# Layer-norm and quantised-activation transposes: hi/lo halves packed into one tensor, transposed by DMA two tiles at a time, with the feed-forward transposes moved from TensorE to the SP queue

A Trainium2 kernel in raw Bass, reviewed for correctness before it was run.

## The reference

~~~python
import numpy as np
import jax
import jax.numpy as jnp
def _softmax(x, axis=-1):
    return jax.nn.softmax(x, axis=axis)
def _gelu(x):
    return jax.nn.gelu(x, approximate=True)
def _silu(x):
    return jax.nn.silu(x)
def _sigmoid(x):
    return jax.nn.sigmoid(x)
def _layernorm(x, axis=-1, eps=1e-05):
    m = jnp.mean(x, axis=axis, keepdims=True)
    v = jnp.var(x, axis=axis, keepdims=True)
    return (x - m) / jnp.sqrt(v + eps)
def _scatter_add(tgt, idx, src, axis=0):
    return tgt.at[idx].add(src)
def _segment_sum(src, seg, n):
    return jax.ops.segment_sum(src, seg, n)
kernel_name = 'mk_flamingo_gated_d1_seqx_r2_012892'
def setup_inputs(seed: int=0):
    np.random.seed(seed)
    _w = jnp.asarray
    def _rec_inputs():
        import jax
        import jax.numpy as jnp
        _rk = jax.random.key(seed)
        x = -0.0003929 + 0.9999 * jax.random.normal(jax.random.fold_in(_rk, 1), (8, 1024, 512), jnp.float32)
        _lenS = 1024 - jax.random.randint(jax.random.fold_in(_rk, 7), (8,), 0, max(1, 1024 // 4) + 1, jnp.int32)
        _lenS2 = 64 - jax.random.randint(jax.random.fold_in(_rk, 8), (8,), 0, max(1, 64 // 4) + 1, jnp.int32)
        _ctx_512P = jax.random.normal(jax.random.fold_in(_rk, 11), (8, 16, 256), jnp.float32)
        _ctx_512c = jax.random.dirichlet(jax.random.fold_in(_rk, 511), 0.3 * jnp.ones((16,), jnp.float32), (8, 64))
        _ctx_512t = jnp.einsum('bsk,bkd->bsd', _ctx_512c, _ctx_512P)
        _ctx_512t = _ctx_512t * jax.lax.rsqrt(jnp.mean(jnp.square(_ctx_512t)) + 1e-12) * 0.953939
        ctx_512 = -1.39393e-06 + 0.999914 * (_ctx_512t + 0.3 * jax.random.normal(jax.random.fold_in(_rk, 611), (8, 64, 256), jnp.float32))
        _g = jax.random.normal(jax.random.fold_in(_rk, 9001), (2, 1), jnp.float32)
        _g = jnp.sign(_g) * jnp.maximum(jnp.abs(_g), 1.0) + (_g == 0) * 1.0
        g_xattn = _g[0]
        g_ffn = _g[1]
        return (x, ctx_512, g_xattn, g_ffn)
    x, ctx_512, g_xattn, g_ffn = _rec_inputs()
    def _L0_xattn_setup():
        import jax, jax.numpy as jnp
        import numpy as np
        HEADS = 16
        D_MODEL = 512
        IMG_MODEL = 256
        D_K = D_MODEL // HEADS
        key = jax.random.key(seed)
        ks = jax.random.split(key, 12)
        B, LQ, LKV = (8, 1024, 512)
        s_dm = 1.0 / np.sqrt(D_MODEL)
        s_im = 1.0 / np.sqrt(IMG_MODEL)
        return {'q': jax.random.normal(ks[0], (B, LQ, D_MODEL), jnp.float32), 'k': jax.random.normal(ks[1], (B, LKV, IMG_MODEL), jnp.float32), 'v': jax.random.normal(ks[2], (B, LKV, IMG_MODEL), jnp.float32), 'Wq': jax.random.normal(ks[3], (D_MODEL, D_MODEL), jnp.float32) * s_dm, 'bq': jnp.zeros((D_MODEL,), jnp.float32), 'Wk': jax.random.normal(ks[4], (IMG_MODEL, D_MODEL), jnp.float32) * s_im, 'bk': jnp.zeros((D_MODEL,), jnp.float32), 'Wv': jax.random.normal(ks[5], (IMG_MODEL, D_MODEL), jnp.float32) * s_im, 'bv': jnp.zeros((D_MODEL,), jnp.float32), 'Wo': jax.random.normal(ks[6], (D_MODEL, D_MODEL), jnp.float32) * s_dm, 'bo': jnp.zeros((D_MODEL,), jnp.float32)}
    _L0_xattn_all = _L0_xattn_setup()
    _L0_xattn_in = {k: v for k, v in _L0_xattn_all.items() if k in ('Wq', 'bq', 'Wk', 'bk', 'Wv', 'bv', 'Wo', 'bo')}
    del _L0_xattn_all
    def _L0_ffn_setup():
        import jax, jax.numpy as jnp
        import numpy as np
        B, S, D_IN, D_OUT = (16, 2048, 512, 512)
        ACT_BITS = 8
        QB = float(2 ** (ACT_BITS - 1) - 1)
        key = jax.random.key(seed)
        k1, k2, k3 = jax.random.split(key, 3)
        x = jax.random.normal(k1, (B, S, D_IN), dtype=jnp.float32)
        ternary_weight = jax.random.randint(k2, (D_OUT, D_IN), 0, 3, dtype=jnp.int32)
        bias = jax.random.normal(k3, (D_OUT,), dtype=jnp.float32)
        act_scale = (jnp.max(jnp.abs(x)) / QB).astype(jnp.float32)
        return {'x': x, 'ternary_weight': ternary_weight, 'bias': bias, 'act_scale': act_scale}
    _L0_ffn_all = _L0_ffn_setup()
    _L0_ffn_in = {k: v for k, v in _L0_ffn_all.items() if k in ('ternary_weight', 'bias', 'act_scale')}
    del _L0_ffn_all
    return {'x': x, 'ctx_512': ctx_512, 'g_xattn': g_xattn, 'g_ffn': g_ffn, 'L0_xattn_Wq': _L0_xattn_in['Wq'], 'L0_xattn_bq': _L0_xattn_in['bq'], 'L0_xattn_Wk': _L0_xattn_in['Wk'], 'L0_xattn_bk': _L0_xattn_in['bk'], 'L0_xattn_Wv': _L0_xattn_in['Wv'], 'L0_xattn_bv': _L0_xattn_in['bv'], 'L0_xattn_Wo': _L0_xattn_in['Wo'], 'L0_xattn_bo': _L0_xattn_in['bo'], 'L0_ffn_ternary_weight': _L0_ffn_in['ternary_weight'], 'L0_ffn_bias': _L0_ffn_in['bias'], 'L0_ffn_act_scale': _L0_ffn_in['act_scale']}
def reference(x, ctx_512, g_xattn, g_ffn, L0_xattn_Wq, L0_xattn_bq, L0_xattn_Wk, L0_xattn_bk, L0_xattn_Wv, L0_xattn_bv, L0_xattn_Wo, L0_xattn_bo, L0_ffn_ternary_weight, L0_ffn_bias, L0_ffn_act_scale):
    import jax
    import jax.numpy as jnp
    def _L0_xattn_ref(q, k, v, Wq, bq, Wk, bk, Wv, bv, Wo, bo):
        import jax, jax.numpy as jnp
        import numpy as np
        HEADS = 16
        D_MODEL = 512
        IMG_MODEL = 256
        D_K = D_MODEL // HEADS
        B, LQ, _ = q.shape
        LKV = k.shape[1]
        qh = (q @ Wq + bq).reshape(B, LQ, HEADS, D_K).transpose(0, 2, 1, 3)
        kh = (k @ Wk + bk).reshape(B, LKV, HEADS, D_K).transpose(0, 2, 1, 3)
        vh = (v @ Wv + bv).reshape(B, LKV, HEADS, D_K).transpose(0, 2, 1, 3)
        scale = 1.0 / np.sqrt(D_K)
        scores = jnp.einsum('bhqd,bhkd->bhqk', qh, kh) * scale
        attn = jax.nn.softmax(scores, axis=-1)
        out = jnp.einsum('bhqk,bhkd->bhqd', attn, vh)
        concat = out.transpose(0, 2, 1, 3).reshape(B, LQ, D_MODEL)
        return concat @ Wo + bo
    def _L0_ffn_ref(x, ternary_weight, bias, act_scale):
        import jax, jax.numpy as jnp
        import numpy as np
        B, S, D_IN, D_OUT = (16, 2048, 512, 512)
        ACT_BITS = 8
        QB = float(2 ** (ACT_BITS - 1) - 1)
        scale = jnp.maximum(act_scale, 1e-05)
        x_int = jnp.clip(jnp.round(x / scale), -QB, QB)
        x_dq = jnp.nan_to_num(x_int * scale, nan=0.0, posinf=10000.0, neginf=-10000.0)
        w = ternary_weight.astype(jnp.float32) - 1.0
        return jnp.einsum('bsi,oi->bso', x_dq, w) + bias
    x = x + jnp.tanh(g_xattn[0]) * _L0_xattn_ref(_layernorm(x, axis=-1), ctx_512, ctx_512, L0_xattn_Wq, L0_xattn_bq, L0_xattn_Wk, L0_xattn_bk, L0_xattn_Wv, L0_xattn_bv, L0_xattn_Wo, L0_xattn_bo)
    x = x + jnp.tanh(g_ffn[0]) * _L0_ffn_ref(_layernorm(x, axis=-1), L0_ffn_ternary_weight, L0_ffn_bias, L0_ffn_act_scale)
    return x
_drawn_inputs = setup_inputs
def setup_inputs(seed=0):
    import zlib
    import numpy as np
    out = dict(_drawn_inputs(seed))
    spreads = {'L0_xattn_bq': (0.0, 0.339),
     'L0_xattn_bk': (0.0, 0.8),
     'L0_xattn_bv': (0.0, 0.1),
     'L0_xattn_bo': (0.0, 0.1)}
    factors = {}
    for name, (base, spread) in spreads.items():
        noise = np.random.default_rng([zlib.crc32(name.encode()), seed]).standard_normal(out[name].shape)
        drawn = base * np.exp(spread * noise) if base else spread * noise
        out[name] = jnp.asarray(drawn.astype(out[name].dtype))
    for name, factor in factors.items():
        out[name] = (out[name] * factor).astype(out[name].dtype)
    return out
~~~

## The kernel before

This version passed the check below.

Parts that the change does not touch are left out, as marked.

~~~python
from contextlib import ExitStack
import concourse.bass as bass
from concourse import mybir
P = 128
D = 512
HEADS = 16
DK = D // HEADS
B, L, KEYS, DI = 8, 1024, 64, 256
GT = 512
T = GT // P
G = B * L // GT
GPB = L // GT
C = D // P
HPC = P // DK
PAIRS = HEADS // 2
CI = DI // P
VW = 2 * DK + 2
WSCALE = 16.0
PSCALE_LN = 6 * 0.6931471805599453
SM_SCALE = float(DK) ** -0.5 / WSCALE
EPS = 1e-5
QB = 127.0
MAGIC = 12582912.0
FMAX = 3.0e38
# ... lines 25 to 28 left out
ALU = mybir.AluOpType
ACT = mybir.ActivationFunctionType
AX_X = mybir.AxisListType.X
LOOP_START, LOOP_END, LAST_STEP = 1, G - 3, G
def has(g):
    return not isinstance(g, int) or 0 <= g < G
def build(nc, x, ctx_in, g_x, g_f, wq, bq, wk, bk, wv, bv, wo, bo, wt, bias, act_scale, out):
    x_g = x.rearrange("b (g p t) d -> (b g) p t d", g=GPB, p=P)
    out_g = out.rearrange("b (g p t) d -> (b g) p t d", g=GPB, p=P)
    with ExitStack() as ctx:
        def sb(name, shape, dt):
            return ctx.enter_context(nc.sbuf_tensor(name, shape, dt))
        def sem(name):
            return ctx.enter_context(nc.semaphore(name))
        ps_score = ctx.enter_context(nc.psum_tensor("ps_score", [P, 2, 1024], F32))
        ps_proj = ctx.enter_context(nc.psum_tensor("ps_proj", [P, 2, 512], F32))
        ps_tr = ctx.enter_context(nc.psum_tensor("ps_tr", [P, 2, 512], F32))
        x_in = sb("x_in", [P, 2, T, D], F32)
        res = sb("res", [P, 2, T, D], F32)
        xn = sb("xn", [P, 2, D], F32)
        xn_hi = sb("xn_hi", [P, T, D], F16)
        xn_lo = sb("xn_lo", [P, T, D], F16)
        xnT_hi = sb("xnT_hi", [P, 2, C, GT], F16)
        xnT_lo = sb("xnT_lo", [P, 2, C, GT], F16)
        qT_hi = sb("qT_hi", [P, C, GT], F16)
        qT_lo = sb("qT_lo", [P, C, GT], F16)
        q_hilo = sb("q_hilo", [P, PAIRS, GT], F16)
        q_max = sb("q_max", [P, PAIRS, GT], F16)
        nmax = sb("nmax", [P, T, HEADS], BF16)
        nmaxT = sb("nmaxT", [HEADS, GT], F16)
# ... lines 59 to 61 left out
        rden = sb("rden", [P, T, HEADS], F32)
        att = sb("att", [P, T, D], F32)
        attT_hi = sb("attT_hi", [P, C, GT], F16)
        attT_lo = sb("attT_lo", [P, C, GT], F16)
        y = sb("y", [P, T, D], F32)
        yq = sb("yq", [P, T, D], BF16)
        yqT = sb("yqT", [P, C, GT], BF16)
        st1 = sb("st1", [P, T, 6], F32)
        mv1 = sb("mv1", [P, 4, T], F32)
        ve1 = sb("ve1", [P, T], F32)
        rstd1 = sb("rstd1", [P, 2, T], F32)
        nb1 = sb("nb1", [P, 2, T], F32)
        sum2 = sb("sum2", [P, T], F32)
# ... lines 75 to 109 left out
        ctx32 = p32[:, 0, :].rearrange("p (r n) -> p r n", r=C)
        kv32 = p32[:, 1, :].rearrange("p (a n) -> p a n", a=2)
        ctxT_hi = attT_hi[:, 0:CI, :]
        ctxT_lo = attT_hi[:, CI:C, :]
        wk_hi, wk_lo = attT_lo[:, 0:2, :], attT_lo[:, 2:4, :]
        wv_hi, wv_lo = yq[:, 0:2, :].bitcast(F16), yq[:, 2:4, :].bitcast(F16)
        wtb = yqT[:, :, :]
        v2_hi, v2_lo = (res[:, 1, i:i + 2, :].bitcast(F16).rearrange("p a (m n) -> p (a m) n", m=2)
                        for i in (0, 2))
        x_loaded = [sem("x_loaded0"), sem("x_loaded1")]
        res_loaded = [sem("res_loaded0"), sem("res_loaded1")]
        out_stored = [sem("out_stored0"), sem("out_stored1")]
        ctx_loaded, wk_loaded, wv_loaded, wq_loaded, wo_loaded, wt_loaded = (
# ... lines 123 to 125 left out
        zeroed, gates_ready, chain = sem("zeroed"), sem("gates_ready"), sem("chain")
        bq16_ready = sem("bq16_ready")
        wq_hi_ready, wq_ready, wo_hi_ready, wo_ready = (
            sem(n) for n in ("wq_hi_ready", "wq_ready", "wo_hi_ready", "wo_ready"))
        wk_hi_ready, wk_ready, wv_hi_ready, wv_ready = (
            sem(n) for n in ("wk_hi_ready", "wk_ready", "wv_hi_ready", "wv_ready"))
        v_moved, xn_seen = sem("v_moved"), sem("xn_seen")
        ctx_transposed, ctxT_hi_ready, ctxT_ready = (
            sem(n) for n in ("ctx_transposed", "ctxT_hi_ready", "ctxT_ready"))
        kv_projected, kv32_ready, kv_hi_ready, kv_split = (
            sem(n) for n in ("kv_projected", "kv32_ready", "kv_hi_ready", "kv_split"))
        wtb_ready, wt_transposed, wt_ready = (sem(n) for n in ("wtb_ready", "wt_transposed", "wt_ready"))
        biases_ready = sem("biases_ready")
# ... lines 139 to 150 left out
        att_transposed, attT_hi_ready, attT_ready = (
            sem(n) for n in ("att_transposed", "attT_hi_ready", "attT_ready"))
        res_biased, wo_done, x1_ready = sem("res_biased"), sem("wo_done"), sem("x1_ready")
        nmean2_done, sq2_done, ve2_done, rstd2_done, a2_done, ln2_done = (
            sem(n) for n in ("nmean2_done", "sq2_done", "ve2_done", "rstd2_done", "a2_done", "ln2_done"))
        y_ready, y_dve_ready, yq_ready = sem("y_ready"), sem("y_dve_ready"), sem("yq_ready")
        yq_transposed, yqT_ready = sem("yq_transposed"), sem("yqT_ready")
        x1_biased, ffn_done, out_ready = sem("x1_biased"), sem("ffn_done"), sem("out_ready")
        block = ctx.enter_context(nc.Block())
        def place_keys(b, copy):
            for dst, row, src in ((kb_hi, 0, kT_hi), (kb_hi, 64, kT_hi), (kb_lo, 0, kT_lo)):
                for j in range(HPC):
                    row_j = row + j % 2 * DK
                    copy(dst[row_j:row_j + DK, j // 2:PAIRS:2, j % 2 * KEYS:(j % 2 + 1) * KEYS],
                         src[j * DK:(j + 1) * DK, :, bass.ts(b, KEYS)]).then_inc(kb_ready, 1)
        def run_steps(engine, step):
            with engine.Fori(0, (LOOP_END - LOOP_START) // 2) as it:
# ... lines 168 to 172 left out
        def _(sp):
# ... lines 174 to 181 left out
            for dst, src in ((bq_c[:, :], bq),
# ... lines 183 to 186 left out
                             (bias_b[:, :], bias.rearrange("(a b) -> a b", a=1).partition_broadcast(P))):
                sp.dma_start(dst, src).then_inc(small_loaded, 16)
            sp.dma_start(wt32, wt.rearrange("(k p) n -> p k n", p=P)).then_inc(wt_loaded, 16)
            sp.dma_start(wo32, wo.rearrange("(k p) n -> p k n", p=P)).then_inc(wo_loaded, 16)
            for slot in range(2):
                sp.sem_inc(out_stored[slot], 16)
            sp.wait_ge(zeroed, 6)
            def transpose_xn(g, slot, t):
                sp.wait_ge(xn_split, T * g + t + 1)
                sp.sem_inc(xn_seen, 1)
                for dst, src in ((xnT_hi, xn_hi), (xnT_lo, xn_lo)):
                    sp.dma_start(dst[:, slot, :, t * P:(t + 1) * P], src[:, t, :], transpose=True).then_inc(xnT_ready, 16)
            def place_queries(s):
                for n in range(2):
                    sp.wait_ge(qT_ready, C * (s + 1) + 2 * n + 2)
                    if has(s):
                        sp.sem_inc(queries_seen, 1)
                        sp.wait_ge(scored, C * s + 2 * n + 2)
                    for dst, row, src in ((q_hilo, 0, qT_hi), (q_hilo, 64, qT_lo), (q_max, 0, qT_hi)):
                        for j in range(2):
                            sp.dma_start(dst[row:row + 64, 4 * n + j:4 * n + j + 3:2, :],
                                         src[64 * j:64 * j + 64, 2 * n:2 * n + 2, :]).then_inc(q_placed, 16)
            def place_values(b):
                for dst, row in ((vb_hi, 0), (vb_lo, KEYS)):
                    for h in range(2):
                        sp.dma_start(dst[h * KEYS:(h + 1) * KEYS, :, h * DK:(h + 1) * DK],
                                     v_all[row:row + KEYS, bass.ts(b, 1), :]
                                     .rearrange("p o (a e d) -> p (o a) e d", e=2, d=DK)[:, :, h, :]).then_inc(vb_ready, 16)
            def step(s, b, slot):
                last_of_batch = slot == 1 and has(s) and has(s + 1)
                if has(s + 3):
                    sp.wait_ge(xn_ready, T * (s + 2))
                    sp.dma_start(x_in[:, 1 - slot, :, :], x_g[s + 3]).then_inc(x_loaded[1 - slot], 16)
                if has(s):
                    sp.wait_ge(out_stored[slot], 16 * (b + 1))
                    sp.dma_start(res[:, slot, :, :], x_g[s]).then_inc(res_loaded[slot], 16)
                if has(s + 2):
                    for t in range(T):
                        transpose_xn(s + 2, slot, t)
                if has(s + 1):
                    place_queries(s)
                if has(s - 1):
                    sp.wait_ge(out_ready, T * s)
                    sp.dma_start(out_g[s - 1], res[:, 1 - slot, :, :]).then_inc(out_stored[1 - slot], 16)
                if last_of_batch:
                    sp.wait_ge(pv_done, T * (s + 1))
                    place_values(b + 1)
            for t in range(T):
                transpose_xn(0, 0, t)
            sp.wait_ge(xn_ready, T)
            sp.dma_start(x_in[:, 0, :, :], x_g[2]).then_inc(x_loaded[0], 16)
            sp.wait_ge(kv_split, C + B // 2)
            for half_n in range(2):
                for row, src in ((0, v2_hi), (KEYS, v2_lo)):
                    sp.dma_start(v_all[row:row + KEYS, half_n:B:2, :],
                                 src[half_n * KEYS:(half_n + 1) * KEYS, :, :]).then_inc(v_moved, 16)
            for t in range(T):
                transpose_xn(1, 1, t)
            place_queries(-1)
            sp.wait_ge(v_moved, 64)
            place_values(0)
            step(0, 0, 0)
            run_steps(sp, step)
            for slot in range(2):
                sp.wait_ge(out_stored[slot], 16 * (G // 2 + 1))
        @block.tensor
        def _(pe):
            def split_mm(dst, pairs, k0, k1):
                for n, (lhsT, rhs) in enumerate(pairs):
                    last = pe.matmul(dst, lhsT, rhs, start=k0 and n == 0, stop=k1 and n == len(pairs) - 1)
                return last
            def project_q(g, s, slot, c, ks=range(C)):
                if ks[0] > 0:
                    pass
                elif c >= 2:
                    pe.wait_ge(qT_ready, C * g + c - 1)
                elif has(s - 1):
                    pe.wait_ge(x1_ready, T * (s - 1) + c + 3)
                elif has(g - 1):
                    pe.wait_ge(qT_ready, C * (g - 1) + c + 3)
                if c == 0 and ks[0] == 0:
                    pe.wait_ge(xnT_ready, 32 * T * (g + 1))
                cs = slice(c * P, (c + 1) * P)
                for k in ks:
                    last = split_mm(ps_proj[:, c % 2, :],
                                    ((wq_hi[:, k, cs], xnT_hi[:, slot, k, :]),
                                     (wq_hi[:, k, cs], xnT_lo[:, slot, k, :]),
                                     (wq_lo[:, k, cs], xnT_hi[:, slot, k, :])), k == 0, k == C - 1)
                if ks[-1] == C - 1:
                    last.then_inc(q_projected, 1)
            def score_for_max(s, b, t):
                if t >= 2:
                    pe.wait_ge(max_ready, T * s + t - 1)
                elif has(s - 1):
                    pe.wait_ge(att_ready, 2 * (T * (s - 1) + t + 3))
                if t == 0:
                    pe.wait_ge(q_placed, 192 * (s + 1))
                    pe.wait_ge(kb_ready, 3 * HPC * (b + 1))
                for p in range(PAIRS):
                    last = pe.matmul(ps_score[:, t % 2, p * P:(p + 1) * P], q_hilo[:, p, t * P:(t + 1) * P],
                                     kb_hi[:, p, :], start=True, stop=True)
                last.then_inc(max_scored, 1)
            def transpose_max(s, half_n):
                if has(s - 1):
                    pe.wait_ge(attT_ready, T * (s - 1) + half_n + 3)
                pe.wait_ge(max_ready, T * s + 2 * half_n + 2)
                bank = ps_tr[:, half_n, 0:P].bitcast(BF16)
                for t in range(2):
                    last = pe.transpose(bank[0:HEADS, t * P:(t + 1) * P], nmax[:, 2 * half_n + t, :], identb[:, :])
                last.then_inc(max_transposed, 1)
            def score(s, c):
                if c >= 2:
# ... lines 299 to 302 left out
                for j in range(2):
# ... lines 304 to 306 left out
                    last = pe.matmul(dst, kb_lo[:, p, :], q_max[:, p, :], start=False, stop=True)
                last.then_inc(scored, 1)
            def apply_v(s, b, t):
                if t >= 2:
# ... lines 311 to 318 left out
                for p in range(PAIRS):
# ... lines 320 to 323 left out
                              skip_group_check=True)
                    last = pe.matmul(dst, pT_lo[:, p, ts], vb_hi[:, p, :], start=False, stop=True)
                last.then_inc(pv_done, 1)
            def transpose_att(s, t):
                if t >= 2:
                    pe.wait_ge(attT_ready, T * s + t - 1)
                elif has(s - 1):
                    pe.wait_ge(yqT_ready, 2 * (s - 1) + t + 1)
                else:
                    pe.wait_ge(maxT_ready, 2 * s + t + 1)
                pe.wait_ge(att_ready, 2 * (T * s + t + 1))
                for c in range(C):
                    last = pe.transpose(ps_tr[:, t % 2, c * P:(c + 1) * P], att[:, t, c * P:(c + 1) * P], ident[:, :])
                last.then_inc(att_transposed, 1)
            def project_out(g, s, t):
                if t >= 2:
                    pe.wait_ge(x1_ready, T * g + t - 1)
                pe.wait_ge(attT_ready, T * g + t + 1)
                ts = slice(t * P, (t + 1) * P)
                for k in range(C):
                    last = split_mm(ps_proj[:, t % 2, :],
                                    ((attT_hi[:, k, ts], wo_hi[:, k, :]), (attT_hi[:, k, ts], wo_lo[:, k, :]),
                                     (attT_lo[:, k, ts], wo_hi[:, k, :])), k == 0, k == C - 1)
                last.then_inc(wo_done, 1)
            def transpose_yq(g, s, half_n):
                if has(s):
                    pe.wait_ge(maxT_ready, 2 * s + half_n + 1)
                else:
                    pe.wait_ge(attT_ready, T * g + half_n + 3)
                pe.wait_ge(yq_ready, T * g + 2 * half_n + 2)
                bank = ps_tr[:, half_n, :].bitcast(BF16)
                for t in range(2):
                    for c in range(C):
                        last = pe.transpose(bank[:, (c * 2 + t) * P:(c * 2 + t + 1) * P],
                                            yq[:, 2 * half_n + t, c * P:(c + 1) * P], identb[:, :])
                last.then_inc(yq_transposed, 1)
            def feed_forward(g, s, t):
                if t >= 2:
                    pe.wait_ge(out_ready, T * g + t - 1)
                elif has(s + 1):
                    pe.wait_ge(qT_ready, C * (s + 1) + t + 3)
                else:
                    pe.wait_ge(x1_ready, T * g + t + 3)
                pe.wait_ge(yqT_ready, 2 * g + t // 2 + 1)
                for k in range(C):
                    last = pe.matmul(ps_proj[:, t % 2, :], yqT[:, k, t * P:(t + 1) * P], wt_T[:, k, :],
                                     start=k == 0, stop=k == C - 1)
                last.then_inc(ffn_done, 1)
            def step(s, b, slot):
                for t in range(T):
                    if has(s - 1):
                        project_out(s - 1, s, t)
# ... lines 376 to 390 left out
                    project_q(s + 1, s, 1 - slot, 0, range(C // 2, C))
                for c in range(C):
                    if 0 < c < C - 1 and has(s + 1):
                        project_q(s + 1, s, 1 - slot, c)
                    if has(s):
                        score(s, c)
                if has(s - 1):
                    transpose_yq(s - 1, s, 0)
                if has(s + 1):
                    project_q(s + 1, s, 1 - slot, C - 1)
                if has(s - 1):
                    transpose_yq(s - 1, s, 1)
                for t in range(T):
                    if has(s - 1):
                        feed_forward(s - 1, s, t)
                    if has(s):
                        apply_v(s, b, t)
                    if has(s) and t >= 2:
# ... lines 409 to 411 left out
            for k in range(CI):
                for r in range(C):
                    last = pe.transpose(ps_score[:, 0, k * 512 + r * P:k * 512 + (r + 1) * P],
                                        ctx32[:, r, k * P:(k + 1) * P], ident[:, :])
            last.then_inc(ctx_transposed, 1)
            pe.wait_ge(ctxT_ready, 1)
            pe.wait_ge(wk_ready, 1)
            def project_kv(n):
# ... lines 420 to 424 left out
                for k in range(CI):
# ... lines 426 to 429 left out
                    last = split_mm(ps_score[:, 1, (n % 2) * 512:(n % 2 + 1) * 512], pairs, k == 0, k == CI - 1)
                last.then_inc(kv_projected, 1)
            for n in range(C + B // 2):
                project_kv(n)
            def transpose_wt(k):
# ... lines 435 to 439 left out
                for o in range(C):
                    last = pe.transpose(bank[:, o * P:(o + 1) * P], wtb[:, o, k * P:(k + 1) * P], identb[:, :])
                last.then_inc(wt_transposed, 1)
            pe.wait_ge(wq_ready, C)
            for c in range(C):
# ... lines 445 to 472 left out
        def _(act):
            def copy(dst, src, scale=1.0):
                return nc.scalar.activation(dst, src, ACT.Copy, scale=scale)
            def normalise(g, slot, t):
                if t == 0:
                    act.wait_ge(ln1_done, g + 1)
                n = T * g + t - 1
                if not isinstance(n, int) or n > 0:
                    act.wait_ge(xn_split, n)
                nc.scalar.activation(xn[:, t % 2, :], x_in[:, slot, t, :], ACT.Identity, scale=rstd1[:, slot, t:t + 1],
                                     bias=nb1[:, slot, t:t + 1]).then_inc(xn_ready, 1)
            def high_xn(g, t):
                if t == 0 and has(g - 1):
                    act.wait_ge(xnT_ready, 32 * T * g)
                act.wait_ge(xn_ready, T * g + t + 1)
                copy(xn_hi[:, t, :], xn[:, t % 2, :]).then_inc(xn_hi_ready, 1)
            def high_qT(g, c):
                act.wait_ge(q_projected, C * g + c + 1)
                nc.scalar.activation(qT_hi[:, c, :], ps_proj[:, c % 2, :], ACT.Identity,
                                     bias=bq16[:, c:c + 1]).then_inc(qT_hi_ready, 1)
            def max_rows(s, half_n):
                act.wait_ge(max_transposed, 2 * s + half_n + 1)
                copy(nmaxT[0:HEADS, half_n * 2 * P:(half_n + 1) * 2 * P],
                     ps_tr[:, half_n, 0:P].bitcast(BF16)[0:HEADS, :], 1.0 / 16).then_inc(maxT_ready, 1)
            def probabilities(s, c):
                act.wait_ge(scored, C * s + c + 1)
                if c >= 2:
                    act.wait_ge(p_ready, (C - 1) * s + c - 1)
                elif has(s - 1):
                    if c == 0:
                        act.wait_ge(p_ready, (C - 1) * s)
                    else:
                        act.wait_ge(p_last_ready, s)
                nc.scalar.activation(p32[:, c % 2, :], ps_score[:, c % 2, :], ACT.Exp, scale=SM_SCALE,
                                     bias=PSCALE_LN).then_inc(p32_ready, 1)
                nc.scalar.activation(pT_hi[:, 2 * c:2 * c + 2, :].rearrange("p a n -> p (a n)"), ps_score[:, c % 2, :],
                                     ACT.Exp, scale=SM_SCALE, bias=PSCALE_LN).then_inc(p_hi_ready, 1)
            def deviation2(g, slot, t):
                act.wait_ge(nmean2_done, T * g + t + 1)
                nc.scalar.activation(y[:, t, :], res[:, slot, t, :], ACT.Square, bias=nmean2[:, t:t + 1],
                                     accum_out=sq2[:, t:t + 1]).then_inc(sq2_done, 1)
            def scaled_norm2(g, slot, t):
                if t == 2:
                    act.wait_ge(ln2_done, g + 1)
                nc.scalar.activation(y[:, t, :], res[:, slot, t, :], ACT.Identity, scale=a2[:, t:t + 1],
                                     bias=nb2[:, t:t + 1]).then_inc(y_ready, 1)
            def high_attT(s, t):
                act.wait_ge(att_transposed, T * s + t + 1)
                copy(attT_hi[:, :, t * P:(t + 1) * P],
                     ps_tr[:, t % 2, :].rearrange("p (c n) -> p c n", c=C)).then_inc(attT_hi_ready, 1)
            def step(s, b, slot):
                if has(s + 2):
# ... lines 525 to 550 left out
                if slot == 1 and has(s) and has(s + 1):
                    act.wait_ge(scored, C * (s + 1))
                    place_keys(b + 1, copy)
                if has(s):
                    for t in range(2):
                        high_attT(s, t)
            def high_kv(n):
                act.wait_ge(kv32_ready, n + 1)
                copy(kT_hi[:, n, :] if n < C else v2_hi[:, n - C, :], kv32[:, n % 2, :]).then_inc(kv_hi_ready, 1)
            act.wait_ge(wk_loaded, 16)
            copy(wk_hi, wk32, WSCALE).then_inc(wk_hi_ready, 1)
            act.wait_ge(ctx_transposed, 1)
            copy(ctxT_hi, ps_score[:, 0, :].rearrange("p (k n) -> p k n", k=CI)).then_inc(ctxT_hi_ready, 1)
            act.wait_ge(wv_loaded, 16)
            copy(wv_hi, wv32, WSCALE).then_inc(wv_hi_ready, 1)
            high_kv(0)
            high_kv(1)
            high_kv(2)
            act.wait_ge(wq_loaded, 16)
            for n in range(2):
                for t in (2 * n, 2 * n + 1):
# ... lines 572 to 574 left out
                for k in (2 * n, 2 * n + 1):
                    copy(wq_hi[:, k, :], wq32[:, k, :], WSCALE).then_inc(wq_hi_ready, 1)
            high_kv(5)
            high_kv(6)
            high_kv(7)
            act.wait_ge(small_loaded, 16 * 6)
            nc.scalar.activation(gate[:, :], sc_in[:, 0:2], ACT.Tanh).then_inc(gates_ready, 1)
            act.wait_ge(bq16_ready, 1)
            for c in range(C):
                high_qT(0, c)
                normalise(1, 1, c)
                high_xn(1, c)
                act.wait_ge(wt_transposed, c + 1)
                copy(wt_T[:, c, :], ps_score[:, 0, (c % 2) * 512:(c % 2) * 512 + 256].bitcast(BF16)).then_inc(wt_ready, 1)
            for t in range(T):
                normalise(2, 0, t)
                high_xn(2, t)
            act.wait_ge(q_placed, 192)
            high_qT(1, 0)
            act.wait_ge(wo_loaded, 16)
            for k in range(C):
                copy(wo_hi[:, k, :], wo32[:, k, :], WSCALE).then_inc(wo_hi_ready, 1)
            high_qT(1, 1)
            max_rows(0, 0)
# ... lines 599 to 608 left out
        def _(dve):
            V = nc.vector
# ... lines 611 to 615 left out
            def variance(g, st, st_done, mv, mv_done, ve, ve_done):
                dve.wait_ge(st_done, T * (g + 1))
                V.tensor_tensor(mv[:, 1, :], st[:, :, 1], st[:, :, 4], ALU.subtract).then_inc(mv_done, 1)
                V.scalar_tensor_tensor(out=mv[:, 2, :], in0=st[:, :, 2], scalar=EPS * D, in1=st[:, :, 5],
                                       op0=ALU.add, op1=ALU.add).then_inc(mv_done, 1)
                V.tensor_tensor(mv[:, 0, :], st[:, :, 1], st[:, :, 4], ALU.add).then_inc(mv_done, 1)
                dve.wait_ge(mv_done, 4 * g + 1)
                V.scalar_tensor_tensor(out=mv[:, 3, :], in0=mv[:, 1, :], scalar=0.25, in1=mv[:, 1, :],
                                       op0=ALU.mult, op1=ALU.mult).then_inc(mv_done, 1)
                dve.wait_ge(mv_done, 4 * (g + 1))
                V.scalar_tensor_tensor(out=ve[:, :], in0=mv[:, 2, :], scalar=1.0 / D, in1=mv[:, 3, :],
                                       op0=ALU.mult, op1=ALU.add).then_inc(ve_done, 1)
            def stats1(b1, slot, t):
                if t == 0:
                    dve.wait_ge(x_loaded[slot], 16 * b1)
                V.bn_stats(st1[:, t, :], x_in[:, slot, t, :]).then_inc(st1_done, 1)
            def low_p_last(s):
                dve.wait_ge(p_hi_ready, C * (s + 1))
                V.tensor_tensor(pT_lo[:, PAIRS - 2:PAIRS, :].rearrange("p a n -> p (a n)"), p32[:, (C - 1) % 2, :],
                                pT_hi[:, PAIRS - 2:PAIRS, :].rearrange("p a n -> p (a n)"),
                                ALU.subtract).then_inc(p_last_ready, 1)
            def shift1(g, slot):
                dve.wait_ge(rstd1_done, g + 1)
                V.scalar_tensor_tensor(out=nb1[:, slot, :], in0=mv1[:, 0, :], scalar=-0.5, in1=rstd1[:, slot, :],
                                       op0=ALU.mult, op1=ALU.mult).then_inc(ln1_done, 1)
            def low_xn(g, t):
                dve.wait_ge(xn_hi_ready, T * g + t + 1)
                V.tensor_tensor(xn_lo[:, t, :], xn[:, t % 2, :], xn_hi[:, t, :], ALU.subtract).then_inc(xn_split, 1)
            def low_qT(g, c):
                dve.wait_ge(qT_hi_ready, C * g + c + 1)
                V.scalar_tensor_tensor(out=qT_lo[:, c, :], in0=ps_proj[:, c % 2, :], scalar=bq16[:, c:c + 1],
                                       in1=qT_hi[:, c, :], op0=ALU.add, op1=ALU.subtract).then_inc(qT_ready, 1)
            def row_max(s, t):
                dve.wait_ge(max_scored, T * s + t + 1)
                V.tensor_reduce(nmax[:, t, :], ps_score[:, t % 2, :].rearrange("p (h k) -> p h k", k=KEYS),
                                AX_X, ALU.max, negate=True).then_inc(max_ready, 1)
            def add_attention(g, slot, t):
                dve.wait_ge(res_biased, T * g + t + 1)
# ... lines 654 to 660 left out
            def variance2(g):
                dve.wait_ge(sq2_done, T * (g + 1))
                V.tensor_scalar(ve2[:, :], sq2[:, :], 1.0 / D, EPS, ALU.mult, ALU.add).then_inc(ve2_done, 1)
            def spread_max(s, c):
                dve.wait_ge(maxT_ready, 2 * (s + 1))
                V.tensor_copy(q_max[64:64 + HEADS, 2 * c:2 * c + 2, :],
                              nmaxT[:, :].unsqueeze(1).broadcast_to([HEADS, 2, GT])).then_inc(max_spread, 1)
            def shift2(g):
                dve.wait_ge(rstd2_done, g + 1)
                V.tensor_scalar(a2[:, :], rstd2[:, :], consts[:, 2:3], None, ALU.mult).then_inc(a2_done, 1)
                dve.wait_ge(a2_done, g + 1)
                V.tensor_tensor(nb2[:, :], nmean2[:, :], a2[:, :], ALU.mult).then_inc(ln2_done, 1)
            def scaled_norm2(g, slot, t):
                if t == 0:
                    dve.wait_ge(ln2_done, g + 1)
                V.tensor_scalar(y[:, t, :], res[:, slot, t, :], a2[:, t:t + 1], nb2[:, t:t + 1],
                                ALU.mult, ALU.add).then_inc(y_dve_ready, 1)
            def quantise(g):
                for t in range(T):
                    if t < 2:
                        dve.wait_ge(y_dve_ready, 2 * g + t + 1)
                    else:
                        dve.wait_ge(y_ready, 2 * g + t - 1)
                    V.tensor_scalar(yq[:, t, :], y[:, t, :], MAGIC, MAGIC, ALU.add, ALU.subtract).then_inc(yq_ready, 1)
            def copy_yqT(g, half_n):
                dve.wait_ge(yq_transposed, 2 * g + half_n + 1)
                V.tensor_scalar(yqT[:, :, half_n * 2 * P:(half_n + 1) * 2 * P],
                                ps_tr[:, half_n, :].bitcast(BF16).rearrange("p (c n) -> p c n", c=C),
                                QB, -QB, ALU.min, ALU.max).then_inc(yqT_ready, 1)
            def add_ffn(g, slot, t):
                dve.wait_ge(x1_biased, T * g + t + 1)
                dve.wait_ge(ffn_done, T * g + t + 1)
                V.scalar_tensor_tensor(out=res[:, slot, t, :], in0=ps_proj[:, t % 2, :], scalar=consts[:, 3:4],
                                       in1=res[:, slot, t, :], op0=ALU.mult, op1=ALU.add).then_inc(out_ready, 1)
            def divide(s, t):
                dve.wait_ge(pv_done, T * s + t + 1)
# ... lines 697 to 707 left out
            def low_attT(s, t):
                dve.wait_ge(attT_hi_ready, T * s + t + 1)
                cols = slice(t * P, (t + 1) * P)
                V.tensor_tensor(attT_lo[:, :, cols], ps_tr[:, t % 2, :].rearrange("p (c n) -> p c n", c=C),
                                attT_hi[:, :, cols], ALU.subtract).then_inc(attT_ready, 1)
            def step(s, b, slot):
                for t in range(T):
# ... lines 715 to 741 left out
                for c in range(C):
                    if has(s + 1) and 0 < c < C - 1:
                        low_qT(s + 1, c)
                    if has(s + 3):
                        for t in ((0,), (1, 2), (3,), ())[c]:
                            stats1(b + (slot + 3) // 2 + 1, 1 - slot, t)
                        if c == 2:
                            variance(s + 3, st1, st1_done, mv1, mv1_done, ve1, ve1_done)
                    if c == 1 and has(s - 1):
                        quantise(s - 1)
                if has(s - 1):
                    copy_yqT(s - 1, 0)
                if has(s):
                    low_p_last(s)
                if has(s + 1):
                    low_qT(s + 1, C - 1)
                if has(s - 1):
                    copy_yqT(s - 1, 1)
                for t in range(T):
                    if has(s - 1):
                        add_ffn(s - 1, 1 - slot, t)
                    if t == 1 and has(s + 3):
                        shift1(s + 3, 1 - slot)
                    if has(s):
# ... lines 766 to 768 left out
            def shifted_kv(n):
# ... lines 770 to 773 left out
                if n < C:
                    V.tensor_scalar(kv32[:, n % 2, :], src, 1.0 / WSCALE, bk_c[:, n:n + 1], ALU.mult,
                                    ALU.add).then_inc(kv32_ready, 1)
                else:
                    V.scalar_tensor_tensor(out=kv32[:, n % 2, :], in0=src, scalar=1.0 / WSCALE, in1=bv_b[:, :],
                                           op0=ALU.mult, op1=ALU.add).then_inc(kv32_ready, 1)
            def low_weight(dst, src32, src_hi):
                return V.scalar_tensor_tensor(out=dst, in0=src32, scalar=WSCALE, in1=src_hi,
                                              op0=ALU.mult, op1=ALU.subtract)
# ... lines 783 to 785 left out
            V.tensor_tensor(ctxT_lo, ps_score[:, 0, :].rearrange("p (k n) -> p k n", k=CI), ctxT_hi,
                            ALU.subtract).then_inc(ctxT_ready, 1)
            dve.wait_ge(bk_loaded, 16)
            stats1(1, 0, 0)
# ... lines 790 to 804 left out
            for k in range(C):
# ... lines 806 to 810 left out
                dve.wait_ge(wq_hi_ready, k + 1)
                low_weight(wq_lo[:, k, :], wq32[:, k, :], wq_hi[:, k, :]).then_inc(wq_ready, 1)
            shifted_kv(6)
            shifted_kv(7)
# ... lines 815 to 817 left out
            dve.wait_ge(wt_loaded, 16)
            V.tensor_scalar(wtb, wt32, -1.0, None, ALU.add).then_inc(wtb_ready, 1)
            dve.wait_ge(small_loaded, 16 * 6)
            V.tensor_scalar(bq16[:, :], bq_c[:, :], WSCALE, None, ALU.mult).then_inc(bq16_ready, 1)
# ... lines 822 to 865 left out
        def _(pool):
# ... lines 867 to 873 left out
            def low_p(s, c):
                pool.wait_ge(p_hi_ready, C * s + c + 1)
                gp.tensor_tensor(pT_lo[:, 2 * c:2 * c + 2, :].rearrange("p a n -> p (a n)"), p32[:, c % 2, :],
                                 pT_hi[:, 2 * c:2 * c + 2, :].rearrange("p a n -> p (a n)"),
                                 ALU.subtract).then_inc(p_ready, 1)
            def bias_x(s, b, slot, t):
                if t == 0:
                    pool.wait_ge(res_loaded[slot], 16 * (b + 1))
                gp.tensor_tensor(res[:, slot, t, :], res[:, slot, t, :], bo_b[:, :], ALU.add).then_inc(res_biased, 1)
            def bias_x1(g, slot, t):
                if t < 2:
                    pool.wait_ge(y_dve_ready, 2 * g + t + 1)
                else:
                    pool.wait_ge(y_ready, 2 * g + t - 1)
                gp.tensor_tensor(res[:, slot, t, :], res[:, slot, t, :], bias_b[:, :], ALU.add).then_inc(x1_biased, 1)
            def step(s, b, slot):
                if has(s - 1):
# ... lines 891 to 906 left out
            gp.memset(ident[:, :], 0.0).then_inc(masks_zeroed, 1)
            gp.memset(identb[:, :], 0.0).then_inc(masks_zeroed, 1)
            gp.memset(kb_lo[:, :, :], 0.0).then_inc(masks_zeroed, 1)
            pool.wait_ge(masks_zeroed, 3)
# ... lines 911 to 938 left out
INPUTS = ["x", "ctx_512", "g_xattn", "g_ffn", "L0_xattn_Wq", "L0_xattn_bq", "L0_xattn_Wk", "L0_xattn_bk",
          "L0_xattn_Wv", "L0_xattn_bv", "L0_xattn_Wo", "L0_xattn_bo", "L0_ffn_ternary_weight", "L0_ffn_bias",
          "L0_ffn_act_scale"]
def kernel(**inputs):
# ... lines 943 to 947 left out
    for name in INPUTS:
# ... lines 949 to 954 left out
        args.append(nc.dram_tensor(f"in_{name}", a.shape, mybir.dt.from_np(a.dtype), kind="ExternalInput").ap())
    args.append(nc.dram_tensor("out_x", (B, L, D), F32, kind="ExternalOutput").ap())
# ... lines 957 to 960 left out
~~~

## The change

The change packs the high and low fp16 halves of the normalised input into `xn_hilo`, so that one DMA transpose moves two tiles with both halves, where four DMAs did before. The quantised activations `yq` are now rounded and clipped in SBUF by VectorE and transposed by DMA into `yqT`. This removes the TensorE transposes, their PSUM traffic and the VectorE evacuation. `xnT` and `yqT` become tile-major, so each transpose writes one contiguous run, and the semaphore counts follow the smaller number of DMAs.

~~~diff
--- before.py
+++ after.py
@@ -45,12 +45,10 @@
         ps_tr = ctx.enter_context(nc.psum_tensor("ps_tr", [P, 2, 512], F32))
         x_in = sb("x_in", [P, 2, T, D], F32)
         res = sb("res", [P, 2, T, D], F32)
         xn = sb("xn", [P, 2, D], F32)
-        xn_hi = sb("xn_hi", [P, T, D], F16)
-        xn_lo = sb("xn_lo", [P, T, D], F16)
-        xnT_hi = sb("xnT_hi", [P, 2, C, GT], F16)
-        xnT_lo = sb("xnT_lo", [P, 2, C, GT], F16)
+        xn_hilo = sb("xn_hilo", [P, T, 2, D], F16)
+        xnT = sb("xnT", [P, 2, T, 2, C, P], F16)
         qT_hi = sb("qT_hi", [P, C, GT], F16)
         qT_lo = sb("qT_lo", [P, C, GT], F16)
         q_hilo = sb("q_hilo", [P, PAIRS, GT], F16)
         q_max = sb("q_max", [P, PAIRS, GT], F16)
@@ -64,9 +62,9 @@
         attT_hi = sb("attT_hi", [P, C, GT], F16)
         attT_lo = sb("attT_lo", [P, C, GT], F16)
         y = sb("y", [P, T, D], F32)
         yq = sb("yq", [P, T, D], BF16)
-        yqT = sb("yqT", [P, C, GT], BF16)
+        yqT = sb("yqT", [P, T, C, P], BF16)
         st1 = sb("st1", [P, T, 6], F32)
         mv1 = sb("mv1", [P, 4, T], F32)
         ve1 = sb("ve1", [P, T], F32)
         rstd1 = sb("rstd1", [P, 2, T], F32)
@@ -112,9 +110,9 @@
         ctxT_hi = attT_hi[:, 0:CI, :]
         ctxT_lo = attT_hi[:, CI:C, :]
         wk_hi, wk_lo = attT_lo[:, 0:2, :], attT_lo[:, 2:4, :]
         wv_hi, wv_lo = yq[:, 0:2, :].bitcast(F16), yq[:, 2:4, :].bitcast(F16)
-        wtb = yqT[:, :, :]
+        wtb = yqT[:, :, :, :].rearrange("p t c n -> p t (c n)")
         v2_hi, v2_lo = (res[:, 1, i:i + 2, :].bitcast(F16).rearrange("p a (m n) -> p (a m) n", m=2)
                         for i in (0, 2))
         x_loaded = [sem("x_loaded0"), sem("x_loaded1")]
         res_loaded = [sem("res_loaded0"), sem("res_loaded1")]
@@ -128,9 +126,9 @@
         wq_hi_ready, wq_ready, wo_hi_ready, wo_ready = (
             sem(n) for n in ("wq_hi_ready", "wq_ready", "wo_hi_ready", "wo_ready"))
         wk_hi_ready, wk_ready, wv_hi_ready, wv_ready = (
             sem(n) for n in ("wk_hi_ready", "wk_ready", "wv_hi_ready", "wv_ready"))
-        v_moved, xn_seen = sem("v_moved"), sem("xn_seen")
+        v_moved, split_seen = sem("v_moved"), sem("split_seen")
         ctx_transposed, ctxT_hi_ready, ctxT_ready = (
             sem(n) for n in ("ctx_transposed", "ctxT_hi_ready", "ctxT_ready"))
         kv_projected, kv32_ready, kv_hi_ready, kv_split = (
             sem(n) for n in ("kv_projected", "kv32_ready", "kv_hi_ready", "kv_split"))
@@ -153,9 +151,9 @@
         res_biased, wo_done, x1_ready = sem("res_biased"), sem("wo_done"), sem("x1_ready")
         nmean2_done, sq2_done, ve2_done, rstd2_done, a2_done, ln2_done = (
             sem(n) for n in ("nmean2_done", "sq2_done", "ve2_done", "rstd2_done", "a2_done", "ln2_done"))
         y_ready, y_dve_ready, yq_ready = sem("y_ready"), sem("y_dve_ready"), sem("yq_ready")
-        yq_transposed, yqT_ready = sem("yq_transposed"), sem("yqT_ready")
+        y_rounded, yqT_ready = sem("y_rounded"), [sem("yqT_ready0"), sem("yqT_ready1")]
         x1_biased, ffn_done, out_ready = sem("x1_biased"), sem("ffn_done"), sem("out_ready")
         block = ctx.enter_context(nc.Block())
         def place_keys(b, copy):
             for dst, row, src in ((kb_hi, 0, kT_hi), (kb_hi, 64, kT_hi), (kb_lo, 0, kT_lo)):
@@ -190,23 +188,31 @@
             sp.dma_start(wo32, wo.rearrange("(k p) n -> p k n", p=P)).then_inc(wo_loaded, 16)
             for slot in range(2):
                 sp.sem_inc(out_stored[slot], 16)
             sp.wait_ge(zeroed, 6)
-            def transpose_xn(g, slot, t):
-                sp.wait_ge(xn_split, T * g + t + 1)
-                sp.sem_inc(xn_seen, 1)
-                for dst, src in ((xnT_hi, xn_hi), (xnT_lo, xn_lo)):
-                    sp.dma_start(dst[:, slot, :, t * P:(t + 1) * P], src[:, t, :], transpose=True).then_inc(xnT_ready, 16)
-            def place_queries(s):
+            def transpose_xn(g, slot):
                 for n in range(2):
-                    sp.wait_ge(qT_ready, C * (s + 1) + 2 * n + 2)
-                    if has(s):
-                        sp.sem_inc(queries_seen, 1)
-                        sp.wait_ge(scored, C * s + 2 * n + 2)
-                    for dst, row, src in ((q_hilo, 0, qT_hi), (q_hilo, 64, qT_lo), (q_max, 0, qT_hi)):
-                        for j in range(2):
-                            sp.dma_start(dst[row:row + 64, 4 * n + j:4 * n + j + 3:2, :],
-                                         src[64 * j:64 * j + 64, 2 * n:2 * n + 2, :]).then_inc(q_placed, 16)
+                    sp.wait_ge(xn_split, T * g + 2 * n + 2)
+                    sp.sem_inc(split_seen, 1)
+                    tiles = slice(2 * n, 2 * n + 2)
+                    sp.dma_start(xnT[:, slot, tiles, :, :, :].rearrange("p t h c n -> p (t h c) n"),
+                                 xn_hilo[:, tiles, :, :].rearrange("p t h d -> p (t h d)"),
+                                 transpose=True).then_inc(xnT_ready, 16)
+            def transpose_yq(g, n):
+                sp.wait_ge(yq_ready, 2 * g + n + 1)
+                sp.sem_inc(split_seen, 1)
+                tiles = slice(2 * n, 2 * n + 2)
+                sp.dma_start(yqT[:, tiles, :, :].rearrange("p t c n -> p (t c) n"),
+                             yq[:, tiles, :].rearrange("p t d -> p (t d)"), transpose=True).then_inc(yqT_ready[n], 16)
+            def place_queries(s, n):
+                sp.wait_ge(qT_ready, C * (s + 1) + 2 * n + 2)
+                if has(s):
+                    sp.sem_inc(queries_seen, 1)
+                    sp.wait_ge(scored, C * s + 2 * n + 2)
+                for dst, row, src in ((q_hilo, 0, qT_hi), (q_hilo, 64, qT_lo), (q_max, 0, qT_hi)):
+                    for j in range(2):
+                        sp.dma_start(dst[row:row + 64, 4 * n + j:4 * n + j + 3:2, :],
+                                     src[64 * j:64 * j + 64, 2 * n:2 * n + 2, :]).then_inc(q_placed, 16)
             def place_values(b):
                 for dst, row in ((vb_hi, 0), (vb_lo, KEYS)):
                     for h in range(2):
                         sp.dma_start(dst[h * KEYS:(h + 1) * KEYS, :, h * DK:(h + 1) * DK],
@@ -220,30 +226,32 @@
                 if has(s):
                     sp.wait_ge(out_stored[slot], 16 * (b + 1))
                     sp.dma_start(res[:, slot, :, :], x_g[s]).then_inc(res_loaded[slot], 16)
                 if has(s + 2):
-                    for t in range(T):
-                        transpose_xn(s + 2, slot, t)
-                if has(s + 1):
-                    place_queries(s)
+                    transpose_xn(s + 2, slot)
+                for n in range(2):
+                    if has(s + 1):
+                        place_queries(s, n)
+                    if n == 0 and has(s - 1):
+                        transpose_yq(s - 1, 0)
+                        transpose_yq(s - 1, 1)
                 if has(s - 1):
                     sp.wait_ge(out_ready, T * s)
                     sp.dma_start(out_g[s - 1], res[:, 1 - slot, :, :]).then_inc(out_stored[1 - slot], 16)
                 if last_of_batch:
                     sp.wait_ge(pv_done, T * (s + 1))
                     place_values(b + 1)
-            for t in range(T):
-                transpose_xn(0, 0, t)
+            transpose_xn(0, 0)
             sp.wait_ge(xn_ready, T)
             sp.dma_start(x_in[:, 0, :, :], x_g[2]).then_inc(x_loaded[0], 16)
             sp.wait_ge(kv_split, C + B // 2)
             for half_n in range(2):
                 for row, src in ((0, v2_hi), (KEYS, v2_lo)):
                     sp.dma_start(v_all[row:row + KEYS, half_n:B:2, :],
                                  src[half_n * KEYS:(half_n + 1) * KEYS, :, :]).then_inc(v_moved, 16)
-            for t in range(T):
-                transpose_xn(1, 1, t)
-            place_queries(-1)
+            transpose_xn(1, 1)
+            place_queries(-1, 0)
+            place_queries(-1, 1)
             sp.wait_ge(v_moved, 64)
             place_values(0)
             step(0, 0, 0)
             run_steps(sp, step)
@@ -264,15 +272,15 @@
                     pe.wait_ge(x1_ready, T * (s - 1) + c + 3)
                 elif has(g - 1):
                     pe.wait_ge(qT_ready, C * (g - 1) + c + 3)
                 if c == 0 and ks[0] == 0:
-                    pe.wait_ge(xnT_ready, 32 * T * (g + 1))
+                    pe.wait_ge(xnT_ready, 32 * (g + 1))
                 cs = slice(c * P, (c + 1) * P)
                 for k in ks:
+                    high, low = (xnT[:, slot, :, i, k, :] for i in range(2))
                     last = split_mm(ps_proj[:, c % 2, :],
-                                    ((wq_hi[:, k, cs], xnT_hi[:, slot, k, :]),
-                                     (wq_hi[:, k, cs], xnT_lo[:, slot, k, :]),
-                                     (wq_lo[:, k, cs], xnT_hi[:, slot, k, :])), k == 0, k == C - 1)
+                                    ((wq_hi[:, k, cs], high), (wq_hi[:, k, cs], low), (wq_lo[:, k, cs], high)),
+                                    k == 0, k == C - 1)
                 if ks[-1] == C - 1:
                     last.then_inc(q_projected, 1)
             def score_for_max(s, b, t):
                 if t >= 2:
@@ -326,10 +334,8 @@
                 last.then_inc(pv_done, 1)
             def transpose_att(s, t):
                 if t >= 2:
                     pe.wait_ge(attT_ready, T * s + t - 1)
-                elif has(s - 1):
-                    pe.wait_ge(yqT_ready, 2 * (s - 1) + t + 1)
                 else:
                     pe.wait_ge(maxT_ready, 2 * s + t + 1)
                 pe.wait_ge(att_ready, 2 * (T * s + t + 1))
                 for c in range(C):
@@ -344,30 +350,18 @@
                     last = split_mm(ps_proj[:, t % 2, :],
                                     ((attT_hi[:, k, ts], wo_hi[:, k, :]), (attT_hi[:, k, ts], wo_lo[:, k, :]),
                                      (attT_lo[:, k, ts], wo_hi[:, k, :])), k == 0, k == C - 1)
                 last.then_inc(wo_done, 1)
-            def transpose_yq(g, s, half_n):
-                if has(s):
-                    pe.wait_ge(maxT_ready, 2 * s + half_n + 1)
-                else:
-                    pe.wait_ge(attT_ready, T * g + half_n + 3)
-                pe.wait_ge(yq_ready, T * g + 2 * half_n + 2)
-                bank = ps_tr[:, half_n, :].bitcast(BF16)
-                for t in range(2):
-                    for c in range(C):
-                        last = pe.transpose(bank[:, (c * 2 + t) * P:(c * 2 + t + 1) * P],
-                                            yq[:, 2 * half_n + t, c * P:(c + 1) * P], identb[:, :])
-                last.then_inc(yq_transposed, 1)
             def feed_forward(g, s, t):
                 if t >= 2:
                     pe.wait_ge(out_ready, T * g + t - 1)
                 elif has(s + 1):
                     pe.wait_ge(qT_ready, C * (s + 1) + t + 3)
                 else:
                     pe.wait_ge(x1_ready, T * g + t + 3)
-                pe.wait_ge(yqT_ready, 2 * g + t // 2 + 1)
+                pe.wait_ge(yqT_ready[t // 2], 16 * (g + 1))
                 for k in range(C):
-                    last = pe.matmul(ps_proj[:, t % 2, :], yqT[:, k, t * P:(t + 1) * P], wt_T[:, k, :],
+                    last = pe.matmul(ps_proj[:, t % 2, :], yqT[:, t, k, :], wt_T[:, k, :],
                                      start=k == 0, stop=k == C - 1)
                 last.then_inc(ffn_done, 1)
             def step(s, b, slot):
                 for t in range(T):
@@ -393,14 +387,10 @@
                     if 0 < c < C - 1 and has(s + 1):
                         project_q(s + 1, s, 1 - slot, c)
                     if has(s):
                         score(s, c)
-                if has(s - 1):
-                    transpose_yq(s - 1, s, 0)
                 if has(s + 1):
                     project_q(s + 1, s, 1 - slot, C - 1)
-                if has(s - 1):
-                    transpose_yq(s - 1, s, 1)
                 for t in range(T):
                     if has(s - 1):
                         feed_forward(s - 1, s, t)
                     if has(s):
@@ -482,11 +472,11 @@
                 nc.scalar.activation(xn[:, t % 2, :], x_in[:, slot, t, :], ACT.Identity, scale=rstd1[:, slot, t:t + 1],
                                      bias=nb1[:, slot, t:t + 1]).then_inc(xn_ready, 1)
             def high_xn(g, t):
                 if t == 0 and has(g - 1):
-                    act.wait_ge(xnT_ready, 32 * T * g)
+                    act.wait_ge(xnT_ready, 32 * g)
                 act.wait_ge(xn_ready, T * g + t + 1)
-                copy(xn_hi[:, t, :], xn[:, t % 2, :]).then_inc(xn_hi_ready, 1)
+                copy(xn_hilo[:, t, 0, :], xn[:, t % 2, :]).then_inc(xn_hi_ready, 1)
             def high_qT(g, c):
                 act.wait_ge(q_projected, C * g + c + 1)
                 nc.scalar.activation(qT_hi[:, c, :], ps_proj[:, c % 2, :], ACT.Identity,
                                      bias=bq16[:, c:c + 1]).then_inc(qT_hi_ready, 1)
@@ -639,9 +629,9 @@
                 V.scalar_tensor_tensor(out=nb1[:, slot, :], in0=mv1[:, 0, :], scalar=-0.5, in1=rstd1[:, slot, :],
                                        op0=ALU.mult, op1=ALU.mult).then_inc(ln1_done, 1)
             def low_xn(g, t):
                 dve.wait_ge(xn_hi_ready, T * g + t + 1)
-                V.tensor_tensor(xn_lo[:, t, :], xn[:, t % 2, :], xn_hi[:, t, :], ALU.subtract).then_inc(xn_split, 1)
+                V.tensor_tensor(xn_hilo[:, t, 1, :], xn[:, t % 2, :], xn_hilo[:, t, 0, :], ALU.subtract).then_inc(xn_split, 1)
             def low_qT(g, c):
                 dve.wait_ge(qT_hi_ready, C * g + c + 1)
                 V.scalar_tensor_tensor(out=qT_lo[:, c, :], in0=ps_proj[:, c % 2, :], scalar=bq16[:, c:c + 1],
                                        in1=qT_hi[:, c, :], op0=ALU.add, op1=ALU.subtract).then_inc(qT_ready, 1)
@@ -674,20 +664,18 @@
                 if t == 0:
                     dve.wait_ge(ln2_done, g + 1)
                 V.tensor_scalar(y[:, t, :], res[:, slot, t, :], a2[:, t:t + 1], nb2[:, t:t + 1],
                                 ALU.mult, ALU.add).then_inc(y_dve_ready, 1)
-            def quantise(g):
-                for t in range(T):
+            def quantise(g, n):
+                for t in (2 * n, 2 * n + 1):
                     if t < 2:
                         dve.wait_ge(y_dve_ready, 2 * g + t + 1)
                     else:
                         dve.wait_ge(y_ready, 2 * g + t - 1)
-                    V.tensor_scalar(yq[:, t, :], y[:, t, :], MAGIC, MAGIC, ALU.add, ALU.subtract).then_inc(yq_ready, 1)
-            def copy_yqT(g, half_n):
-                dve.wait_ge(yq_transposed, 2 * g + half_n + 1)
-                V.tensor_scalar(yqT[:, :, half_n * 2 * P:(half_n + 1) * 2 * P],
-                                ps_tr[:, half_n, :].bitcast(BF16).rearrange("p (c n) -> p c n", c=C),
-                                QB, -QB, ALU.min, ALU.max).then_inc(yqT_ready, 1)
+                    V.tensor_scalar(yq[:, t, :], y[:, t, :], MAGIC, MAGIC, ALU.add, ALU.subtract).then_inc(y_rounded, 1)
+                dve.wait_ge(y_rounded, T * g + 2 * n + 2)
+                tiles = yq[:, 2 * n:2 * n + 2, :]
+                V.tensor_scalar(tiles, tiles, QB, -QB, ALU.min, ALU.max).then_inc(yq_ready, 1)
             def add_ffn(g, slot, t):
                 dve.wait_ge(x1_biased, T * g + t + 1)
                 dve.wait_ge(ffn_done, T * g + t + 1)
                 V.scalar_tensor_tensor(out=res[:, slot, t, :], in0=ps_proj[:, t % 2, :], scalar=consts[:, 3:4],
@@ -746,18 +734,14 @@
                         for t in ((0,), (1, 2), (3,), ())[c]:
                             stats1(b + (slot + 3) // 2 + 1, 1 - slot, t)
                         if c == 2:
                             variance(s + 3, st1, st1_done, mv1, mv1_done, ve1, ve1_done)
-                    if c == 1 and has(s - 1):
-                        quantise(s - 1)
-                if has(s - 1):
-                    copy_yqT(s - 1, 0)
+                    if c < 2 and has(s - 1):
+                        quantise(s - 1, c)
                 if has(s):
                     low_p_last(s)
                 if has(s + 1):
                     low_qT(s + 1, C - 1)
-                if has(s - 1):
-                    copy_yqT(s - 1, 1)
                 for t in range(T):
                     if has(s - 1):
                         add_ffn(s - 1, 1 - slot, t)
                     if t == 1 and has(s + 3):
~~~

## The check

The check is the build for the chip, then a run in the instruction-level simulator with its race detector on. The run must end, and the outputs must be finite and agree with the reference within bounds. The ways it can end:

A. it passes
B. a data race: two accesses to the same memory (SBUF, PSUM or DRAM) that nothing orders, a PSUM bank conflict among them
C. a semaphore race: a wait that different increments can meet, or an increment or clear that is not ordered with a wait and can change what the wait sees
D. deadlock or hang: instructions wait on each other for ever, whether the build finds the cycle, the simulator stops, or the run times out
E. NaN or inf turns up in an output or on the way
F. wrong values: finite, but they differ from the reference by more than the check allows
G. a read of memory that was never written or still holds another tile's data, or an access out of bounds
H. the build refuses the kernel: no space, an operand or instruction that the hardware rules do not allow, or a check of the builder such as low-precision accumulation
I. the chip stops the program with an error

## The review, before the run

**`xnT_ready` counts.** Each group now issues two DMAs of 16, so 32 per group. TensorE waits `32 * (g + 1)` and ScalarE waits `32 * g`. The two DMAs share one semaphore, but both waits need the full total. A later group cannot add early: `high_xn(g, 0)` waits for all of group g-1, and `xn_split` of g follows it. Safe.

**`xn_hilo` reuse.** ScalarE rewrites it only after `act.wait_ge(xnT_ready, 32 * g)`. VectorE's `low_xn` follows through `xn_hi_ready`. SP waits `T * g + 2 * n + 2`, which covers both halves of both tiles. Safe.

**`xnT` slot reuse.** `transpose_xn(s + 2, slot)` overwrites what `project_q(s)` read in step s-1. SP has already waited for `qT_ready` at `C * s + 4` in `place_queries(s - 1, 1)`. That chains through VectorE and ScalarE to `q_projected`. Safe.

**`yq`.** The four roundings raise `y_rounded` by four per group. The in-place clip waits `T * g + 2 * n + 2`, so the same-engine read after write is covered. `yq_ready` now rises by two per group, and SP waits `2 * g + n + 1`: 1 and 2 for g = 0, 31 and 32 for g = 15.

VectorE no longer waits directly for the reader of `yq` before the next `quantise`. The chain still closes. `add_ffn(g, t)` waits `ffn_done`, TensorE's `feed_forward` waited `yqT_ready[t // 2]` at `16 * (g + 1)`, and `quantise(g + 1, …)` comes after all four `add_ffn(g, …)` in VectorE order.

**`yqT`.** The DMA for g+1 must follow the matmuls of g. SP's wait on `yq_ready` is met only after VectorE passed `ffn_done` for g. Each half has its own semaphore with one DMA in flight. The startup use as `wtb` ends before `project_out(0)`, whose `wo_done` precedes the first `quantise`. Safe.

**PSUM `ps_tr`.** With `transpose_yq` gone from TensorE, each bank goes from row maxima to attention transposes. `transpose_att(s, t < 2)` waits `maxT_ready` at `2 * s + t + 1`, ScalarE's read of that bank. `transpose_max(s, half_n)` waits `attT_ready` at `T * (s - 1) + half_n + 3`, the last reader of the same bank. `ps_proj` keeps its explicit `qT_ready`, `x1_ready` and `out_ready` waits.

**Deadlock.** `feed_forward(s - 1)` now depends on SP passing `transpose_xn(s + 2)` and `place_queries(s, 0)`. The latter needs `low_qT(s + 1, 1)` and `score(s, 1)`, both ahead of the feed-forward. The second `quantise` half stays at c = 1. The first moves to c = 0, and its `y_dve_ready` producer can only lie before that loop. `low_xn(s + 2)` must lie in the omitted early part of VectorE's step, because the visible c loop has none. Step G issues both y transposes with no query work, so the tail ends. No cycle found.

**Layouts.** The source columns run (t h d) with d = c·128 + p, which gives `xnT[p, slot, t, h, c, n]`. `xnT[:, slot, :, i, k, :]` is four runs of 128, i.e. token t·128 + n as before. `yqT[:, t, k, :]` is the right stationary block. Merged dimensions are contiguous (t step 1024 = 2·512). Allocation is unchanged: 8 KiB for `xn_hilo`, 16 KiB for `xnT`, 4 KiB for `yqT`.

**Numerics.** Rounded values are small integers, exact in bf16. Clipping before the transpose instead of after it gives the same result.

**Build rules.** The transposes are 2-byte, SBUF to SBUF, all from SP, so there is one transposing stream. The 16-block transpose is wider than the earlier 4-block one. The moving operand is now [128, 4, 128] against a [128, 512] output, which is 512 columns and one bank.

**Least trusted place.** The shape acceptance of that three-dimensional `rhs` and of the wider transpose deserves least trust. Next is any omitted line still using the old counts of `yq_ready` or `xnT_ready`.

A 0.80, B 0.05, C 0.02, D 0.04, E 0.01, F 0.02, G 0.01, H 0.04, I 0.01

Forecast: A

## The result

The version passed the check.

## Why

The version passed, so every build, race and value check was met. The chains below explain that from the printed lines. The slips named are not run.

**`xnT_ready`.** Two DMAs per group raise it by 32. TensorE waits `32 * (g + 1)` and ScalarE waits `32 * g`. Both transposes can be in flight on this one semaphore, but no printed wait asks for 16 of the 32, so none of them can be met by a mixture of the two. Group g + 1 cannot add early, because `high_xn(g + 1, 0)` first waits for all of group g. The old factor `32 * T` in TensorE's wait would ask for 128 at g = 0, when group 0 gives 32.

**`yqT_ready`.** Here TensorE does wait for each half separately: `pe.wait_ge(yqT_ready[t // 2], 16 * (g + 1))`. SP issues `transpose_yq(s - 1, 0)` and `transpose_yq(s - 1, 1)` with no completion wait on the first between them. One shared semaphore would let increments of the second DMA meet the wait meant for the first. Two semaphores remove that.

**`yq`.** The roundings raise `y_rounded` by four per group, and the clip waits for 4g + 2 and 4g + 4. That orders the in-place read after the write on the same engine. Clips raise `yq_ready` by two per group, and SP waits for 2g + 1 and 2g + 2, ending at 32 for g = 15. The deleted form `T * g + 2 * half_n + 2` would ask for 64 there and never be met. Leaving `yq_ready` on the rounding would let SP transpose unclipped data, or data being clipped.

**Reuse of `yq` and `yqT`.** `feed_forward(g, t)` waits for the DMA. `add_ffn` waits `ffn_done`, and VectorE runs all four `add_ffn(g, …)` before `quantise(g + 1, …)`. SP also waits `out_ready` at `T * s` in step s, before it transposes into `yqT` in step s + 1.

**`ps_tr`.** Removing the TensorE transposes of `yq` removed a user of both banks. `transpose_att(s, t)` for t < 2 now waits `maxT_ready` at `2 * s + t + 1`, which is ScalarE's read of that bank. `transpose_max` waits `attT_ready` at `T * (s - 1) + half_n + 3`, the last VectorE read of the same bank. Dropping the `yqT_ready` branch without this wait would have left only indirect chains, such as the one through `att_ready`, part of which lies in omitted lines.

**Progress.** SP reaches `transpose_yq` after `place_queries(s, 0)`, which needs `low_qT(s + 1, 1)` and `score(s, 1)`. `score(s, 1)` precedes `feed_forward` on TensorE, and `low_qT(s + 1, 1)` precedes `add_ffn` on VectorE. Putting the y transposes after `place_queries(s, 1)` adds waits on `low_qT(s + 1, C - 1)` and all four scores. These also come before the feed-forward, so by the printed order that placement would cost delay rather than close a cycle.

**Layout.** Merged source columns run (t h d) with d = c·128 + p. The destination `(t h c) n` therefore holds feature block c of tile t. `xnT[:, slot, :, i, k, :]` walks four runs of 128 tokens, in the order the output expects. Swapping t and h on one side would put a tile or a half in the wrong place, if it built at all.

**Not settled.** The early part of VectorE's step and parts of the other engines' steps are left out, so the places of `low_xn(s + 2)` and `scaled_norm2` are inferred from the pass. No printed line waits on `split_seen`. Whether the change is faster is not shown.

## On a chip

No chip run is shown. The Trainium skill's page "DMA: Bandwidth & Descriptors" says two transposing streams in flight together can silently corrupt both outputs; every DMA transpose in the printed code is issued from SP, so that hazard should not arise, though the lines left out are not covered. The real time of the wider transposes is also left open.

## The review in hindsight

The forecast was right. The deciding step was recomputing each changed count against its waits: 32 per group on `xnT_ready`, four on `y_rounded`, two on `yq_ready`, and 16 on each `yqT_ready[n]`. Following the reuse of `yq` through `ffn_done` closed the place where a direct wait had disappeared.

The review also separated the two uses of a DMA semaphore correctly: a shared one where only the total is awaited, and one per half where halves are awaited alone.

For `yqT`, it relied on the path through `yq_ready` and VectorE. SP's own `sp.wait_ge(out_ready, T * s)` gives a shorter proof. The aliases `wv_hi, wv_lo` on `yq` were not mentioned; their lines did not change, though the first half of `quantise` moved from c = 1 to c = 0.

The place named as least trusted, the acceptance of the three-dimensional `rhs` and of the wider transpose, is settled by the pass as far as the build and the simulator go. The suspicion about an omitted line with an old count could not be closed from the printed code; the review named it as a risk.

## What to carry to other kernels

When a change merges several transfers into one, or moves a step to another engine, recompute every semaphore's increments per trip and compare them with every wait, including the last trip. Where two DMAs in flight share a semaphore, check that every wait asks for the full total and that no later transfer can add to it before that total is reached; a wait for one of them alone needs its own semaphore. When a wait is deleted with its step, find which remaining chain now protects each buffer and PSUM bank that it guarded.
